# A change to a kernel

A Trainium2 kernel in raw Bass. Each change is traced through the code before it is run; then its result is given, and at the end why.

## The inputs

From the reference program:

~~~python
kernel_name = 'mk_adj_ffn_d1_adj_r2_7d1583'
~~~

The reference program's inputs, by name, type and shape:

~~~text
x: float32 [2048, 256]
adj: int32 [2048, 2048]
nodemask: int32 [2048]
L0_gnn_h_target: float32 [2048, 256]
L0_gnn_ln1_scale: float32 [256]
L0_gnn_ln1_bias: float32 [256]
L0_gnn_Wq: float32 [256, 256]
L0_gnn_bq: float32 [256]
L0_gnn_Wk: float32 [256, 256]
L0_gnn_bk: float32 [256]
L0_gnn_Wv: float32 [256, 256]
L0_gnn_bv: float32 [256]
L0_gnn_Wo: float32 [256, 256]
L0_gnn_bo: float32 [256]
L0_gnn_ln2_scale: float32 [256]
L0_gnn_ln2_bias: float32 [256]
L0_gnn_W1: float32 [256, 1024]
L0_gnn_W2: float32 [1024, 256]
L0_ffn_gate_w: float32 [8, 256]
L0_ffn_w1: float32 [8, 256, 1024]
L0_ffn_b1: float32 [8, 1024]
L0_ffn_w2: float32 [8, 1024, 256]
L0_ffn_b2: float32 [8, 256]
~~~

## The kernel

This version passes the check below. Parts that the changes do not touch are left out, as marked.

~~~python
from contextlib import ExitStack
import concourse.bass as bass
import concourse.mybir as mybir
F32 = mybir.dt.float32
F16 = mybir.dt.float16
BF16 = mybir.dt.bfloat16
I32 = mybir.dt.int32
ALU = mybir.AluOpType
ACT = mybir.ActivationFunctionType
AX_X = mybir.AxisListType.X
P = 128
EPS = 1e-5
BIG = 1e30
AHEAD_QK = 3
RING = 4
UNITS = 16
def evacuated_by(k, g):
    return "act" if g in (0, 2) or (g == 1 and k % 4 == 0) else "dve"
def evac_count(engine, it, k, g):
    four = {"act": 9, "dve": 7}[engine]
    within = sum(evacuated_by(kk, gg) == engine
                 for kk in range(k % 4 + 1) for gg in range(4) if (kk, gg) <= (k % 4, g))
    return it * (four * UNITS // 4) + (k // 4) * four + within
def wait(eng, sem, value):
    if not isinstance(value, int) or value > 0:
        eng.wait_ge(sem, value)
def peeled(eng, n):
    def run(body):
        body(0)
        with eng.Fori(1, n) as i:
            body(i)
    return run
def hold(eng, sem, value, passed):
    wait(eng, sem, value)
    eng.sem_inc(passed, 1)
def build(nc, x, adj, nodemask, h_target, ln1_scale, ln1_bias, Wq, bq, Wk, bk, Wv, bv, Wo, bo,
          ln2_scale, ln2_bias, W1, W2, gate_w, w1, b1, w2, b2, out):
    N, D = x.shape
    H, HD = 8, D // 8
    NT = N // P
    ND = D // P
    F = W1.shape[1]
    NF = F // P
    E, NFE = w1.shape[0], w1.shape[2] // P
    CAP = -(-5 * N // (4 * E))
    SLOTS = E * CAP
    ROWS = [P, P, CAP - 2 * P]
    NG = 4
    GT = NT // NG
    GW = GT * P
    ROUNDS = NT * H // UNITS
    HG = 4
    SCALE = 1.0 / float(HD) ** 0.5
    FAR = float(1 << 20)
    assert GW == 512 and NT == 16 and 4 * HD == P and UNITS == 2 * H
    slots_in = nc.dram_tensor("slots_in", (SLOTS, D), F32, kind="Internal").ap()
    slots_out = nc.dram_tensor("slots_out", (SLOTS, D), F32, kind="Internal").ap()
    with ExitStack() as ctx:
        def sb(name, shape, dt=F32):
            return ctx.enter_context(nc.sbuf_tensor(name, shape, dt))
        def sem(name):
            return ctx.enter_context(nc.semaphore(name))
        ps = ctx.enter_context(nc.psum_tensor("ps", [P, 8, 512], F32))
        xn = sb("xn", [P, NT, D])
# ... lines 65 to 68 left out
        wqkvo = sb("wqkvo", [P, 4, ND, D])
# ... lines 70 to 73 left out
        ident = sb("ident", [P, P])
        fold = sb("fold", [P, HD])
        before = sb("before", [P, P])
# ... lines 77 to 99 left out
        def view(arena, at, words, dt=F32):
            a = arena[:, at:at + words]
            return a if dt == F32 else a.bitcast(dt)
# ... lines 103 to 114 left out
        ctxT = view(keys_q_arena, 6144, 1024).rearrange("p (k n) -> p k n", k=ND)
# ... lines 116 to 125 left out
        chosen_in, chosen_out = (view(work, 1824 + 8 * i, 8).rearrange("p (t k) -> p t k", t=GT) for i in range(2))
        chunk_sel, sel_before = (view(work, 1840 + 8 * i, 8) for i in range(2))
        top, total, inv = (view(work, 1856 + 16 * i, 16) for i in range(3))
        weight = [view(work, 1904 + 16 * i, 16) for i in range(2)]
# ... lines 130 to 138 left out
        eout = [view(keys_q_arena, 9856 + 768 * i, 768).rearrange("p (j d) -> p j d", j=3) for i in range(2)]
        got = [xn, ht]
        x_in = [sem(f"x_in{g}") for g in range(NG)]
        ht_in = [sem(f"ht_in{g}") for g in range(NG)]
        w_in, small_in, rows_in, mask_row_in, mask_row_ready, zero_done = map(
            sem, ("w_in", "small_in", "rows_in", "mask_row_in", "mask_row_ready", "zero_done"))
        consts, gp_step, zeros_set = map(sem, ("consts", "gp_step", "zeros_set"))
        ln_step, sqrt_done = sem("ln_step"), sem("sqrt_done")
        prep_dve, prep_pe = sem("prep_dve"), sem("prep_pe")
        norm_step, residual_step = sem("norm_step"), sem("residual_step")
        turned1, turned1_out, proj_psum, f_out, hi_out, lo_out = map(
            sem, ("turned1", "turned1_out", "proj_psum", "f_out", "hi_out", "lo_out"))
        v_psum, v_out = sem("v_psum"), sem("v_out")
        stacked = [sem(f"stacked{hq}") for hq in range(4)]
        adj_in, mask_ready, mask_used = sem("adj_in"), sem("mask_ready"), sem("mask_used")
        scores, masked = sem("scores"), sem("masked")
        exp_done, turned = sem("exp_done"), sem("turned")
        pool_passed, dve_passed = sem("pool_passed"), sem("dve_passed")
        evac = {"act": sem("evac_act"), "dve": sem("evac_dve")}
        pv_done, part_out, folded = sem("pv_done"), sem("part_out"), sem("folded")
        rinv_done, ctx_ready = sem("rinv_done"), sem("ctx_ready")
        w1_in, w2_in, x2_in = sem("w1_in"), sem("w2_in"), sem("x2_in")
        cxT_psum, cxT_out, wo_psum, attn_step, u_ready = map(
            sem, ("cxT_psum", "cxT_out", "wo_psum", "attn_step", "u_ready"))
        uT_psum, uT_out, h_psum, h_out, y_psum, y_out, xn3_ready = map(
            sem, ("uT_psum", "uT_out", "h_psum", "h_out", "y_psum", "y_out", "xn3_ready"))
        n3T_psum, n3T_out, gate_psum, gate_out = map(sem, ("n3T_psum", "n3T_out", "gate_psum", "gate_out"))
        ln2_step, ln3_step, sqrt2, sqrt3 = map(sem, ("ln2_step", "ln3_step", "sqrt2", "sqrt3"))
        rank_step, sel_ready, pos_psum, pos_out, slot_step = map(
            sem, ("rank_step", "sel_ready", "pos_psum", "pos_out", "slot_step"))
        weight_step, gate_exp = sem("weight_step"), sem("gate_exp")
        routed, scattered = sem("routed"), sem("scattered")
        ew_in, xin_in, b2_in, eo_stored = ([sem(f"{name}{i}") for i in range(2)]
                                           for name in ("ew_in", "xin_in", "b2_in", "eo_stored"))
        xinT_psum, xinT_out, eh_psum, eh_out, eo_psum, eo_out, b1_ready = map(
            sem, ("xinT_psum", "xinT_out", "eh_psum", "eh_out", "eo_psum", "eo_out", "b1_ready"))
        gathered = [sem(f"gathered{g}") for g in range(NG)]
        mixed, mix_step, stored = sem("mixed"), sem("mix_step"), sem("stored")
        def moments(v, n, st, base, ln_step=ln_step):
            m, a, b, ve, r = mean[:, 0:n], tmpa[:, 0:n], tmpb[:, 0:n], vare[:, 0:n], rstd[:, 0:n]
            v.tensor_tensor(m, st[:, :, 1], st[:, :, 4], ALU.add).then_inc(ln_step, 1)
            v.tensor_tensor(a, st[:, :, 1], st[:, :, 4], ALU.subtract).then_inc(ln_step, 1)
            v.tensor_tensor(b, st[:, :, 2], st[:, :, 5], ALU.add).then_inc(ln_step, 1)
            v.wait_ge(ln_step, base + 3)
            v.tensor_scalar(m, m, 0.5, None, ALU.mult).then_inc(ln_step, 1)
            v.scalar_tensor_tensor(out=ve, in0=a, scalar=0.25, in1=a, op0=ALU.mult, op1=ALU.mult).then_inc(ln_step, 1)
            v.wait_ge(ln_step, base + 5)
            v.scalar_tensor_tensor(out=a, in0=b, scalar=1.0 / D, in1=ve, op0=ALU.mult, op1=ALU.add).then_inc(ln_step, 1)
            v.wait_ge(ln_step, base + 6)
            v.tensor_scalar(ve, a, EPS, None, ALU.add).then_inc(ln_step, 1)
# ... lines 189 to 201 left out
        LN_STEPS = 12
        LN_CHUNK = GT + LN_STEPS
        A_STEPS = 10
        RANK_STEPS, SLOT_STEPS = 5, 13
        STACKS = 16 * 4 * 4
        NORM1 = NT + LN_STEPS
        def rounds(eng, body, n=ROUNDS):
            body(0, True, False)
            with eng.Fori(1, n - 1) as it:
                body(it, False, False)
            body(n - 1, False, True)
        block = ctx.enter_context(nc.Block())
        @block.sync
        def _(sp):
            def load_tiles(dst, src, arrived, g):
                sp.dma_start(dst[:, g * GT:(g + 1) * GT, :],
                             src[g * GW:(g + 1) * GW, :].rearrange("(j p) d -> p j d", p=P)).then_inc(arrived[g], 16)
            for g in range(NG):
                load_tiles(ht, h_target, ht_in, g)
# ... lines 221 to 225 left out
            for i, w in enumerate((Wq, Wk, Wv, Wo)):
                sp.dma_start(wqkvo[:, i, :, :], w.rearrange("(k p) n -> p k n", p=P)).then_inc(w_in, 16)
            for g in range(NG):
                load_tiles(xn, x, x_in, g)
            sp.dma_start(mask_row.bitcast(I32), nodemask.partition_broadcast(P)).then_inc(mask_row_in, 16)
            for i, r in enumerate((ln1_scale, ln1_bias, bv, bo, ln2_scale, ln2_bias)):
# ... lines 232 to 239 left out
            def stack(dst, parts, hq, tokens):
                for slot, part in enumerate(parts):
                    sp.dma_start(dst[HD * slot:HD * (slot + 1), hq:H:4, tokens],
                                 split[part][HD * hq:HD * (hq + 1), :, tokens]).then_inc(stacked[hq], 16)
            for n in range(4):
                dst, parts = ((qst, (0, 0, 1, 1)), (kst, (2, 3, 2, 3)))[n // 2]
                tokens = slice((n % 2) * N // 2, (n % 2 + 1) * N // 2)
                sp.wait_ge(lo_out, 2 * ND * (n + 1))
                for hq in range(4):
                    for slot, part in enumerate(parts):
                        sp.dma_start(dst[HD * slot:HD * (slot + 1), hq:H:4, tokens],
                                     split[part][HD * hq:HD * (hq + 1), :, tokens]).then_inc(stacked[hq], 16)
            sp.dma_start(w1_sb[:, :, :], W1.rearrange("(k p) n -> p k n", p=P)).then_inc(w1_in, 16)
            with sp.Fori(2, NT) as t:
                sp.wait_ge(mask_ready, t)
                sp.dma_start(adj_sb[:, :], adj[bass.ds(t * P, P), :]).then_inc(adj_in, 16)
            sp.wait_ge(ctx_ready, NT)
            sp.dma_start(x2[:, :, :], x.rearrange("(t p) d -> p t d", p=P)).then_inc(x2_in, 16)
            sp.dma_start(w2_sb[:, :, :], W2.rearrange("(k p) n -> p k n", p=P)).then_inc(w2_in, 16)
            def load_weights(e, i):
                sp.dma_start(ew1[i], w1[bass.ds(e, 1), :, :].rearrange("e (k p) f -> p (e k) f", p=P)).then_inc(ew_in[i], 16)
                sp.dma_start(ew2[i], w2[bass.ds(e, 1), :, :].rearrange("e (k p) f -> p (e k) f", p=P)).then_inc(ew_in[i], 16)
                sp.dma_start(b2_row[i], b2[bass.ds(e, 1), :].rearrange("e d -> (e d)").partition_broadcast(P)).then_inc(b2_in[i], 16)
            def load_rows(e, i):
                sp.dma_start(xin[i][:, 0:2, :],
                             slots_in[bass.ds(e * CAP, 2 * P), :].rearrange("(j p) d -> p j d", p=P)).then_inc(xin_in[i], 16)
                sp.dma_start(xin[i][0:ROWS[2], 2, :],
                             slots_in[bass.ds(e * CAP + 2 * P, ROWS[2]), :]).then_inc(xin_in[i], 16)
            load_weights(0, 0)
            load_weights(1, 1)
            sp.wait_ge(scattered, 16 * 2 * NT)
            load_rows(0, 0)
            load_rows(1, 1)
            def store_rows(e, i):
                sp.dma_start(slots_out[bass.ds(e * CAP, 2 * P), :].rearrange("(j p) d -> p j d", p=P),
                             eout[i][:, 0:2, :]).then_inc(eo_stored[i], 16)
                sp.dma_start(slots_out[bass.ds(e * CAP + 2 * P, ROWS[2]), :],
                             eout[i][0:ROWS[2], 2, :]).then_inc(eo_stored[i], 16)
            with sp.Fori(1, E // 2) as pair:
                for i in range(2):
                    sp.wait_ge(eo_out, 4 * pair + 2 * i - 2)
                    load_weights(pair * 2 + i, i)
                    load_rows(pair * 2 + i, i)
                    store_rows(pair * 2 + i - 2, i)
            for i in range(2):
                sp.wait_ge(eo_out, 2 * (E - 2 + i + 1))
                store_rows(E - 2 + i, i)
            with sp.Fori(0, NG) as g:
                sp.wait_ge(mixed, GT * g + GT)
                sp.dma_start(out[bass.ds(g * GW, GW), :].rearrange("(j p) d -> p j d", p=P),
                             x2[:, bass.ds(g * GT, GT), :]).then_inc(stored, 16)
            sp.wait_ge(stored, 16 * NG)
        @block.gpsimd
        def _(pool):
            pool.memset(mask_sb[1][:, :], 0.0).then_inc(zeros_set, 1)
            for k in range(2):
                pool.memset(choice[:, k, :], float(k)).then_inc(consts, 1)
            pool.memset(ident[:, :], 0.0).then_inc(gp_step, 1)
            pool.memset(fold[:, :], 0.0).then_inc(gp_step, 1)
            pool.memset(before[:, :], 1.0).then_inc(gp_step, 1)
# ... lines 300 to 303 left out
            pool.wait_ge(gp_step, 4)
            pool.affine_select(out=ident[:, :], in_=ident[:, :], compare_op=ALU.not_equal, fill=1.0,
                               base=0, pattern=[[-1, P]], channel_multiplier=1).then_inc(consts, 1)
            pool.affine_select(out=before[:, :], in_=before[:, :], compare_op=ALU.is_gt, fill=0.0,
# ... lines 308 to 334 left out
            with pool.Fori(1, NT // 2) as pair:
                for m in range(2):
                    pool.wait_ge(adj_in, 32 * pair + 16 * m + 16)
                    hold(pool, mask_used, 2 * pair + m - 1, pool_passed)
                    pool.tensor_scalar(mask_sb[m][:, :], adj_sb[:, :], 0.0, BIG, ALU.is_equal, ALU.mult)\
# ... lines 340 to 357 left out
        def _(act):
            def first_root(i):
                act.wait_ge(ln_step, i * NORM1 + NT + 7)
                act.activation(sdev[:, 0:NT], vare[:, 0:NT], ACT.Sqrt).then_inc(sqrt_done, 1)
            def turned_group(n):
                act.wait_ge(turned1, n + 1)
                for c in range(ND):
                    act.activation(turned_c[n % 2][:, c, :], ps[:, 2 * (n % 2) + c, :], ACT.Identity,
                                   scale=cols[:, 2, c:c + 1], bias=cols[:, 3, c:c + 1]).then_inc(turned1_out, 1)
            def high_parts(n):
                g, of_keys = n % NG, n // NG
                act.wait_ge(f_out, n + 1)
                for c in range(ND):
                    bias = cols[:, 1 if of_keys else 4, c:c + 1]
                    act.activation(split[2 * of_keys][:, c, g * GW:(g + 1) * GW], masked_c[n % 2][:, c, :],
                                   ACT.Identity, bias=bias).then_inc(hi_out, 1)
# ... lines 374 to 389 left out
            def exponentials(it, k, half):
                n, s = it * UNITS + k, k % UNITS
                if half == 0:
                    wait(act, masked, 2 * n + 2)
                    if s % H == 0:
                        wait(act, ctx_ready, it * 2 + k // H - 1)
                part = logits[s % RING][:, half * 1024:(half + 1) * 1024]
                act.activation(part, part, ACT.Exp, bias=least[:, 1, s:s + 1], scale=-1.0,
                               accum_out=rowsum[:, half, s:s + 1]).then_inc(exp_done, 1)
            def copy_out(it, k, g):
                n = it * UNITS + k
                if g == 0:
                    wait(act, pv_done, n - 1)
                wait(act, turned, 4 * n + g + 1)
                act.activation(probsT[k % 2][:, g * 512:(g + 1) * 512], ps[:, 4 + g % 2, :], ACT.Copy)\
                   .then_inc(evac["act"], 1)
            def partial_contexts(it, k):
                G = it * (UNITS // HG) + (k - 5) // HG
                wait(act, pv_done, G * HG + HG)
                wait(act, folded, G)
                act.activation(ctx_part, ps[:, 6, :], ACT.Copy).then_inc(part_out, 1)
            def act_round(it, first, last):
                for k in range(UNITS):
                    if k % HG == 1 and not (first and k < 5):
                        partial_contexts(it, k)
                    for g in range(4):
                        if evacuated_by(k, g) == "act":
                            copy_out(it, k, g)
                        if g % 2 == 1 and not (last and k + 2 >= UNITS):
                            exponentials(it, k + 2, g // 2)
            for k in range(2):
                for half in range(2):
                    exponentials(0, k, half)
            for hq in range(4):
                act.wait_ge(stacked[hq], STACKS)
            rounds(act, act_round)
            partial_contexts(ROUNDS, 1)
            def turned_contexts(c):
                act.wait_ge(cxT_psum, c + 1)
                act.activation(ctxT[:, :, :], ps[:, 0:2, :], ACT.Copy).then_inc(cxT_out, 1)
            def root_of_norm(c, ln_step, root):
                act.wait_ge(ln_step, c * LN_CHUNK + GT + 7)
                act.activation(sdev[:, 0:GT], vare[:, 0:GT], ACT.Sqrt).then_inc(root, 1)
            def turned_norm3(c):
                act.wait_ge(n3T_psum, c + 1)
                act.activation(xn3T[:, :, :], ps[:, 0:2, :], ACT.Copy).then_inc(n3T_out, 1)
            turned_contexts(0)
            root_of_norm(0, ln2_step, sqrt2)
            for c in range(NG):
                act.wait_ge(uT_psum, c + 1)
                act.activation(uT[:, :, :], ps[:, 0:2, :], ACT.Copy).then_inc(uT_out, 1)
                for f in range(NF):
                    act.wait_ge(h_psum, c * NF + f + 1)
                    act.activation(hid[:, f, :], ps[:, 4 + (f + 2) % 4, :], ACT.Gelu_apprx_tanh).then_inc(h_out, 1)
                    if f == 1 and c:
                        root_of_norm(c - 1, ln3_step, sqrt3)
                    if f == 3 and c < NG - 1:
                        turned_contexts(c + 1)
                if c:
                    turned_norm3(c - 1)
                if c < NG - 1:
                    root_of_norm(c + 1, ln2_step, sqrt2)
            root_of_norm(NG - 1, ln3_step, sqrt3)
            turned_norm3(NG - 1)
            act.wait_ge(weight_step, 2)
            act.activation(ex, z, ACT.Exp).then_inc(gate_exp, 1)
            with act.Fori(0, E // 2) as pair:
                for i in range(2):
                    act.wait_ge(xinT_psum, pair * 2 + i + 1)
                    act.activation(xinT[:, :, :], ps[:, 0:2, 0:CAP], ACT.Copy).then_inc(xinT_out, 1)
                    act.wait_ge(b1_ready, pair * 2 + i + 1)
                    for f in range(NFE):
                        act.wait_ge(eh_psum, (pair * 2 + i) * NFE + f + 1)
                        act.activation(ehid[i][:, f, :], ps[:, 2 + f % 4, 0:CAP], ACT.Gelu,
                                       bias=b1_e[i][:, f:f + 1]).then_inc(eh_out, 1)
        @block.vector
        def _(v):
            def row_stats(rows, arrived, count):
                for t in range(NT):
                    if arrived and t % GT == 0:
                        v.wait_ge(arrived[t // GT], 16)
                    v.bn_stats(stats[:, t, :], rows[:, t, :]).then_inc(ln_step, 1)
                v.wait_ge(ln_step, count + NT)
            def norm_rows(rows, g):
                for t in range(g * GT, (g + 1) * GT):
                    v.tensor_scalar(rows[:, t, :], rows[:, t, :], mean[:, t:t + 1], rstd[:, t:t + 1],
                                    ALU.subtract, ALU.mult).then_inc(norm_step, 1)
            def mask_group(n):
                g, bank = n % NG, 4 if n >= NG else 4 + 2 * (n % 2)
                if n == 0:
                    v.wait_ge(mask_row_ready, 1)
                v.wait_ge(proj_psum, n + 1)
                wait(v, lo_out, ND * (n - 1))
                v.tensor_tensor(masked_c[n % 2], ps[:, bank:bank + 2, :],
                                mask_row[:, g * GW:(g + 1) * GW].unsqueeze(1).broadcast_to((P, ND, GW)),
                                ALU.mult).then_inc(f_out, 1)
            def low_parts(n):
                g, of_keys = n % NG, n // NG
                v.wait_ge(f_out, n + 1)
                v.wait_ge(hi_out, ND * n + ND)
                for c in range(ND):
                    bias = cols[:, 1 if of_keys else 4, c:c + 1]
                    v.scalar_tensor_tensor(out=split[2 * of_keys + 1][:, c, g * GW:(g + 1) * GW],
                                           in0=masked_c[n % 2][:, c, :], scalar=bias,
                                           in1=split[2 * of_keys][:, c, g * GW:(g + 1) * GW],
                                           op0=ALU.add, op1=ALU.subtract).then_inc(lo_out, 1)
            def masked_values(g):
                v.wait_ge(v_psum, g + 1)
                for j in range(GT):
                    t = g * GT + j
                    v.scalar_tensor_tensor(out=vals[:, t, :], in0=ps[:, 6 + j // 2, (j % 2) * D:(j % 2 + 1) * D],
                                           scalar=nmask[:, t:t + 1], in1=rows_sb[:, 2, :],
                                           op0=ALU.mult, op1=ALU.add).then_inc(v_out, 1)
# ... lines 503 to 516 left out
            v.wait_ge(w_in, 16 * 4)
            v.tensor_scalar(wqkvo[:, 0, :, :], wqkvo[:, 0, :, :], -SCALE, None, ALU.mult).then_inc(prep_dve, 1)
            row_stats(xn, x_in, NORM1)
            v.wait_ge(norm_step, NT)
# ... lines 521 to 545 left out
            def mask_and_reduce(it, k, half):
                n, s = it * UNITS + k, k % UNITS
                if half == 0:
                    wait(v, turned, 4 * (n - RING) + 4)
                    if s % H == 0:
                        wait(v, mask_ready, it * 2 + k // H + 1)
                else:
                    wait(v, masked, 2 * n + 1)
                hold(v, scores, 2 * n + half + 1, dve_passed)
                view3 = (lambda a: a[:, half * 1024:(half + 1) * 1024].rearrange("p (b n) -> p b n", b=2))
                v.tensor_tensor_reduce(
                    out=view3(logits[s % RING]), in0=ps[:, 2 * half:2 * half + 2, :],
                    in1=view3(mask_sb[s // H]), scale=1.0, scalar=3.0e38 if half == 0 else least[:, 0, s:s + 1],
                    op0=ALU.add, op1=ALU.min, accum_out=least[:, half, s:s + 1]).then_inc(masked, 1)
            def copy_out(it, k, g):
                n = it * UNITS + k
                wait(v, pv_done, n - 1)
                wait(v, turned, 4 * n + g + 1)
                v.tensor_copy(probsT[k % 2][:, g * 512:(g + 1) * 512], ps[:, 4 + g % 2, :]).then_inc(evac["dve"], 1)
            def normalise(it, k):
                t, par = it * 2 + (k - 11) // H, ((k - 11) // H) % 2
                wait(v, folded, 2 * t + 2)
                wait(v, exp_done, 2 * (8 * t + 8))
                v.tensor_tensor(rows2[:, par, :], rowsum[:, 0, par * H:par * H + H],
                                rowsum[:, 1, par * H:par * H + H], ALU.add).then_inc(rinv_done, 1)
                wait(v, rinv_done, 2 * t + 1)
                v.reciprocal(rinv[:, par, :], rows2[:, par, :]).then_inc(rinv_done, 1)
                wait(v, rinv_done, 2 * t + 2)
                dst = xn[:, bass.ds(t, 1), :] if not isinstance(t, int) else xn[:, t:t + 1, :]
                v.tensor_tensor(dst.rearrange("p a (h d) -> p (a h) d", h=H),
                                ps[:, 7, 0:D].rearrange("p (h d) -> p h d", h=H),
                                rinv[:, par, :].unsqueeze(2).broadcast_to((P, H, HD)), ALU.mult).then_inc(ctx_ready, 1)
            def dve_round(it, first, last):
                for k in range(UNITS):
                    ahead = not (last and k + AHEAD_QK >= UNITS)
                    for half in range(2):
                        if evacuated_by(k, 2 * half + 1) == "dve":
                            copy_out(it, k, 2 * half + 1)
                        if ahead:
                            mask_and_reduce(it, k + AHEAD_QK, half)
                    if (k + AHEAD_QK) % H == H - 1 and ahead:
                        wait(v, masked, 2 * (it * UNITS + k + AHEAD_QK) + 2)
                        v.sem_inc(mask_used, 1)
                    if k % H == 3 and not (first and k < 11):
                        normalise(it, k)
            for k in range(AHEAD_QK):
                if k == 2:
                    for hq in range(4):
                        v.wait_ge(stacked[hq], STACKS)
                for half in range(2):
                    mask_and_reduce(0, k, half)
            rounds(v, dve_round)
            normalise(ROUNDS, 3)
            v.memset(sel_before, 0.0).then_inc(slot_step, 1)
            row = lambda i: rows_sb[:, i, :].unsqueeze(1).broadcast_to((P, GT, D))
            tiles = lambda c: slice(c * GT, (c + 1) * GT)
            def attention_residual(c):
                step, base = c * A_STEPS, c * LN_CHUNK
                nm = nmask[:, tiles(c)].unsqueeze(2).broadcast_to((P, GT, D))
                wait(v, attn_step, step)
                v.wait_ge(wo_psum, c + 1)
                v.tensor_tensor(u_c, ps[:, 2:4, :].rearrange("p b (j d) -> p (b j) d", j=2), row(3), ALU.add)\
                    .then_inc(attn_step, 1)
                v.wait_ge(attn_step, step + 1)
                v.tensor_tensor(u_c, u_c, nm, ALU.mult).then_inc(attn_step, 1)
                v.wait_ge(attn_step, step + 2)
                v.tensor_tensor(u_c, u_c, ht[:, tiles(c), :], ALU.add).then_inc(attn_step, 1)
                v.wait_ge(attn_step, step + 3)
                for j in range(GT):
                    v.bn_stats(stats[:, j, :], u_c[:, j, :]).then_inc(ln2_step, 1)
                v.wait_ge(ln2_step, base + GT)
                moments(v, GT, stats[:, 0:GT, :], base + GT, ln2_step)
                inverse_root(v, GT, base + GT, sqrt2, c + 1, ln2_step)
                for j in range(GT):
                    v.tensor_scalar(u_c[:, j, :], u_c[:, j, :], mean[:, j:j + 1], rstd[:, j:j + 1],
                                    ALU.subtract, ALU.mult).then_inc(attn_step, 1)
                v.wait_ge(attn_step, step + 7)
                v.tensor_tensor(u_c, u_c, row(4), ALU.mult).then_inc(attn_step, 1)
                v.wait_ge(attn_step, step + 8)
                v.tensor_tensor(u_c, u_c, row(5), ALU.add).then_inc(attn_step, 1)
                v.wait_ge(attn_step, step + 9)
                v.tensor_tensor(u_c, u_c, nm, ALU.mult).then_inc(u_ready, 1)
                if c == 0:
                    v.wait_ge(x2_in, 16)
                v.wait_ge(u_ready, c + 1)
                v.tensor_tensor(x2[:, tiles(c), :], x2[:, tiles(c), :], u_c, ALU.add).then_inc(attn_step, 1)
            def ffn_residual(c):
                base = c * LN_CHUNK
                v.wait_ge(attn_step, (c + 1) * A_STEPS)
                v.wait_ge(y_psum, c + 1)
                v.tensor_tensor(x2[:, tiles(c), :], ps[:, 4:6, :].rearrange("p b (j d) -> p (b j) d", j=2),
                                x2[:, tiles(c), :], ALU.add).then_inc(y_out, 1)
                v.wait_ge(y_out, c + 1)
                for j in range(GT):
                    v.bn_stats(stats[:, j, :], x2[:, c * GT + j, :]).then_inc(ln3_step, 1)
                v.wait_ge(ln3_step, base + GT)
                moments(v, GT, stats[:, 0:GT, :], base + GT, ln3_step)
                inverse_root(v, GT, base + GT, sqrt3, c + 1, ln3_step)
                for j in range(GT):
                    v.tensor_scalar(vals[:, c * GT + j, :], x2[:, c * GT + j, :], mean[:, j:j + 1],
                                    rstd[:, j:j + 1], ALU.subtract, ALU.mult).then_inc(xn3_ready, 1)
# ... lines 647 to 664 left out
            def choose_slots(c):
# ... lines 666 to 669 left out
                v.wait_ge(pos_psum, c + 1)
                v.tensor_copy(p, ps[:, 3, 0:GT * E].rearrange("p (j e) -> p j e", j=GT)).then_inc(pos_out, 1)
                v.wait_ge(pos_out, c + 1)
                v.tensor_scalar(from_slot, p, float(CAP - 1), None, ALU.min).then_inc(slot_step, 1)
                v.tensor_scalar(over, p, float(CAP), FAR, ALU.is_ge, ALU.mult).then_inc(slot_step, 1)
                v.tensor_tensor(to_slot, p, start, ALU.add).then_inc(slot_step, 1)
                v.tensor_tensor(pick, per_choice(rank[:, tiles(c), :]), choice[:, :, :].unsqueeze(1).broadcast_to((P, GT, 2, E)),
                                ALU.is_equal).then_inc(slot_step, 1)
                v.tensor_reduce(chunk_sel, sel[:, tiles(c), :].rearrange("p t e -> p e t"), AX_X, ALU.add)\
                    .then_inc(slot_step, 1)
                v.wait_ge(slot_step, step + 5)
                v.tensor_tensor(from_slot, from_slot, start, ALU.add).then_inc(slot_step, 1)
                v.tensor_tensor(to_slot, to_slot, over, ALU.add).then_inc(slot_step, 1)
                v.tensor_tensor(sel_before, sel_before, chunk_sel, ALU.add).then_inc(slot_step, 1)
                v.wait_ge(slot_step, step + 8)
                v.tensor_tensor(prod_in, pick, per_choice(from_slot), ALU.mult).then_inc(slot_step, 1)
                v.tensor_tensor(prod_out, pick, per_choice(to_slot), ALU.mult).then_inc(slot_step, 1)
                v.wait_ge(slot_step, step + 10)
                v.tensor_reduce(chosen_in, prod_in, AX_X, ALU.add).then_inc(slot_step, 1)
                v.tensor_reduce(chosen_out, prod_out, AX_X, ALU.add).then_inc(slot_step, 1)
                v.wait_ge(slot_step, step + 12)
                v.tensor_copy(idx_in[:, tiles(c), :], chosen_in).then_inc(slot_step, 1)
                v.tensor_copy(idx_out[:, tiles(c), :], chosen_out).then_inc(routed, 1)
            attention_residual(0)
            for c in range(NG):
                if c:
                    ffn_residual(c - 1)
                if c > 1:
                    choose_slots(c - 2)
                if c < NG - 1:
                    attention_residual(c + 1)
                if c:
                    rank_experts(c - 1)
            ffn_residual(NG - 1)
            choose_slots(NG - 2)
            rank_experts(NG - 1)
            choose_slots(NG - 1)
            count = [0]
            def link(ins):
                count[0] += 1
                ins.then_inc(weight_step, 1)
                v.wait_ge(weight_step, count[0])
# ... lines 712 to 728 left out
            @peeled(v, E // 2)
            def _(pair):
                for i in range(2):
                    e = pair * 2 + i
                    v.tensor_copy(b1_e[i], b1T[:, bass.ds(e * NFE, NFE)]).then_inc(b1_ready, 1)
                    v.wait_ge(b2_in[i], pair * 16 + 16)
                    wait(v, eo_stored[i], pair * 32)
                    v.wait_ge(eo_psum, e + 1)
                    v.tensor_tensor(eout[i][:, 0:2, :], ps[:, 6, :].rearrange("p (j d) -> p j d", j=2),
                                    b2_row[i].unsqueeze(1).broadcast_to((P, 2, D)), ALU.add).then_inc(eo_out, 1)
                    v.tensor_tensor(eout[i][0:ROWS[2], 2, :], ps[0:ROWS[2], 7, 0:D], b2_row[i][0:ROWS[2], :], ALU.add)\
                        .then_inc(eo_out, 1)
            for t in range(NT):
                if t % GT == 0:
# ... lines 743 to 749 left out
        def _(pe):
            pe.wait_ge(consts, 7)
            pe.wait_ge(gp_step, 8)
            pe.wait_ge(prep_dve, 1)
            pe.transpose(ps[:, 4, 0:NT], nm_f[:, :], ident[0:NT, 0:NT]).then_inc(prep_pe, 1)
            for k in range(ND):
                last = pe.transpose(ps[:, 5, k * E:(k + 1) * E], gw_rows[:, k * P:(k + 1) * P], ident[0:E, 0:E])
            last.then_inc(prep_pe, 1)
            pe.transpose(ps[:, 6, 0:E * NFE], b1_rows[:, :], ident[0:E * NFE, 0:E * NFE]).then_inc(prep_pe, 1)
            def turn_rows_of(src, g, bank, done):
                for k in range(ND):
                    for j in range(GT):
                        last = pe.transpose(ps[:, bank + k, j * P:(j + 1) * P], src[:, g * GT + j, k * P:(k + 1) * P], ident[:, :])
                last.then_inc(done, 1)
            def turn_normed(n):
                src, g = (ht, n) if n < NG else (xn, n - NG)
                pe.wait_ge(norm_step, GT * (n + 1) + (NT if n >= NG else 0))
                wait(pe, turned1_out, ND * (n - 1))
                turn_rows_of(src, g, 2 * (n % 2), turned1)
# ... lines 769 to 799 left out
            def score(it, k, half):
                n, s = it * UNITS + k, k % UNITS
                if isinstance(n, int) and n < 4 and half == 0:
                    pe.wait_ge(stacked[n], STACKS)
                wait(pe, masked, 2 * (n - 1) + half + 1)
                at = (it * 2 + k // H) * P
                q = qst[:, s % H, bass.ds(at, P)] if not isinstance(at, int) else qst[:, s % H, at:at + P]
                for c in range(2):
                    last = pe.matmul(ps[:, 2 * half + c, :], q, kst[:, s % H, (2 * half + c) * 512:(2 * half + c + 1) * 512],
                                     start=True, stop=True)
                last.then_inc(scores, 1)
            def turn(it, k, g):
                n = it * UNITS + k
                if g % 2 == 0:
                    wait(pe, exp_done, 2 * n + 1 + g // 2)
                pk, pg = (k, g - 2) if g >= 2 else (k - 1, g + 2)
                if not (isinstance(n, int) and n == 0 and g < 2):
                    by = evacuated_by(pk, pg)
                    wait(pe, evac[by], evac_count(by, it, pk, pg))
                for b in range(4):
                    s = 4 * g + b
                    last = pe.transpose(ps[:, 4 + g % 2, b * P:(b + 1) * P], logits[k % RING][:, s * P:(s + 1) * P], ident[:, :])
                last.then_inc(turned, 1)
            def contexts(it, k, half):
                n, h = it * UNITS + k, k % H
                if half == 0:
                    for by in ("act", "dve"):
                        wait(pe, evac[by], evac_count(by, it, k, 3))
                    if k % HG == 0:
                        wait(pe, part_out, it * (UNITS // HG) + k // HG)
                for s in range(8 * half, 8 * half + 8):
                    j = s % 4
                    last = pe.matmul(ps[j * HD:(j + 1) * HD, 6, (h % HG) * P:(h % HG + 1) * P],
                                     vals[:, s, h * HD:(h + 1) * HD], probsT[k % 2][:, s * P:(s + 1) * P],
                                     start=(s < 4), stop=(s >= 12))
                if half:
                    last.then_inc(pv_done, 1)
            def fold_parts(it, k):
                G, g2 = it * (UNITS // HG) + (k - 6) // HG, ((k - 6) // HG) % 2
                wait(pe, part_out, G + 1)
                if g2 == 0:
                    wait(pe, ctx_ready, it * 2 + (k - 6) // H)
                for h in range(HG):
                    at = (g2 * HG + h) * HD
                    last = pe.matmul(ps[:, 7, at:at + HD], ctx_part[:, h * P:(h + 1) * P], fold[:, :],
                                     start=True, stop=True)
                last.then_inc(folded, 1)
            def pe_round(it, first, last):
                for k in range(UNITS):
                    for half in range(2):
                        turn(it, k, 2 * half)
                        turn(it, k, 2 * half + 1)
                        if not (first and k == 0):
                            contexts(it, k - 1, half)
                        if not (last and k + AHEAD_QK >= UNITS):
                            score(it, k + AHEAD_QK, half)
                    if k % HG == 2 and not (first and k < 6):
                        fold_parts(it, k)
            pe.wait_ge(v_out, NT)
            for k in range(AHEAD_QK):
                for half in range(2):
                    score(0, k, half)
            rounds(pe, pe_round)
            contexts(ROUNDS, -1, 0)
            contexts(ROUNDS, -1, 1)
            fold_parts(ROUNDS, 2)
            def turn_chunk(src, done):
                for k in range(ND):
                    for j in range(GT):
                        last = pe.transpose(ps[:, k, j * P:(j + 1) * P], src[:, j, k * P:(k + 1) * P], ident[:, :])
                last.then_inc(done, 1)
            def turn_contexts(c):
                turn_chunk(xn[:, c * GT:(c + 1) * GT, :], cxT_psum)
            def project_contexts(c):
                pe.wait_ge(cxT_out, c + 1)
                wait(pe, pos_out, c - 2)
                for j in range(GT):
                    for k in range(ND):
                        last = pe.matmul(ps[:, 2 + j // 2, (j % 2) * D:(j % 2 + 1) * D], ctxT[:, k, j * P:(j + 1) * P],
                                         wqkvo[:, 3, k, :], start=(k == 0), stop=(k == ND - 1))
                last.then_inc(wo_psum, 1)
            def turn_norm3(c):
                pe.wait_ge(xn3_ready, c * GT + GT)
                turn_chunk(vals[:, c * GT:(c + 1) * GT, :], n3T_psum)
            def gate_logits(c):
                pe.wait_ge(n3T_out, c + 1)
                pe.wait_ge(attn_step, min(c + 2, NG - 1) * A_STEPS + 1)
                for j in range(GT):
                    for k in range(ND):
                        last = pe.matmul(ps[:, 2, j * E:(j + 1) * E], xn3T[:, k, j * P:(j + 1) * P], gwT[:, k, :],
                                         start=(k == 0), stop=(k == ND - 1))
                last.then_inc(gate_psum, 1)
            def queue_positions(c):
                pe.wait_ge(sel_ready, c + 1)
                s = sel[:, c * GT:(c + 1) * GT, :]
                pe.matmul(ps[:, 3, 0:GT * E], before[:, :], s, start=True, stop=False)
                for t in range(1, GT):
                    pe.matmul(ps[:, 3, t * E:GT * E].rearrange("p (t e) -> p t e", e=E), ones[:, :],
                              s[:, t - 1:t, :].broadcast_to((P, GT - t, E)), start=False, stop=False)
                pe.matmul(ps[:, 3, 0:GT * E].rearrange("p (t e) -> p t e", e=E), ones[:, :],
                          sel_before.unsqueeze(1).broadcast_to((P, GT, E)), start=False, stop=True).then_inc(pos_psum, 1)
            pe.wait_ge(ctx_ready, NT)
            turn_contexts(0)
            project_contexts(0)
            pe.wait_ge(w1_in, 16)
            for c in range(NG):
                pe.wait_ge(u_ready, c + 1)
                turn_chunk(u_c, uT_psum)
                pe.wait_ge(uT_out, c + 1)
                for f in range(NF):
                    if f == 2:
                        wait(pe, y_out, c)
                    if f > 3:
                        pe.wait_ge(h_out, c * NF + f - 3)
                    for k in range(ND):
                        last = pe.matmul(ps[:, 4 + (f + 2) % 4, :], w1_sb[:, k, f * P:(f + 1) * P], uT[:, k, :],
                                         start=(k == 0), stop=(k == ND - 1))
                    last.then_inc(h_psum, 1)
                    if f == 3 and c < NG - 1:
                        turn_contexts(c + 1)
                    if f == 3 and c > 1:
                        queue_positions(c - 2)
                if c < NG - 1:
                    project_contexts(c + 1)
                if c:
                    turn_norm3(c - 1)
                if c == 0:
                    pe.wait_ge(w2_in, 16)
                pe.wait_ge(h_out, c * NF + NF)
                for j in range(GT):
                    for f in range(NF):
                        last = pe.matmul(ps[:, 4 + j // 2, (j % 2) * D:(j % 2 + 1) * D], hid[:, f, j * P:(j + 1) * P],
                                         w2_sb[:, f, :], start=(f == 0), stop=(f == NF - 1))
                    if j == 1 and c:
                        gate_logits(c - 1)
                last.then_inc(y_psum, 1)
# ... lines 936 to 939 left out
            def turn_rows(e, i):
                pe.wait_ge(xin_in[i], 32 * (e // 2) + 32 if isinstance(e, int) else 16 * (e - i) + 32)
                for k in range(ND):
                    for j, r in enumerate(ROWS):
                        last = pe.transpose(ps[:, k, j * P:j * P + r], xin[i][0:r, j, k * P:(k + 1) * P], ident[0:r, 0:r])
                last.then_inc(xinT_psum, 1)
            def expert_pair(pair, first, final):
                for i in range(2):
                    e = pair * 2 + i
                    pe.wait_ge(ew_in[i], pair * 32 + 32)
                    pe.wait_ge(xinT_out, e + 1)
                    for f in range(NFE):
# ... lines 952 to 958 left out
                    pe.wait_ge(eh_out, e * NFE + NFE)
                    wait(pe, eo_out, 2 * e)
                    for j, r in enumerate(ROWS):
                        dst = ps[:, 6, j * D:(j + 1) * D] if j < 2 else ps[0:r, 7, 0:D]
# ... lines 963 to 968 left out
_INS = ["x", "adj", "nodemask", "L0_gnn_h_target", "L0_gnn_ln1_scale", "L0_gnn_ln1_bias", "L0_gnn_Wq", "L0_gnn_bq",
# ... lines 970 to 972 left out
def kernel(**inputs):
# ... lines 974 to 978 left out
    for name in _INS:
        a = np.ascontiguousarray(inputs[name])
        arrays[f"in_{name}"] = a
        args.append(nc.dram_tensor(f"in_{name}", a.shape, mybir.dt.from_np(a.dtype), kind="ExternalInput").ap())
    out = nc.dram_tensor("out", inputs["x"].shape, F32, kind="ExternalOutput").ap()
# ... lines 984 to 987 left out
~~~

## The check

Each version is built for the chip and then run in the instruction-level simulator with its race detector on. The run must end, and the outputs must be finite and agree with the reference within bounds. A version can fail by a data race, a semaphore race, a deadlock, NaN or inf, wrong values, a read of memory that it has not written, or a refusal by the build. The simulator fills memory that was never written with NaN and refuses most reads of bytes that still belong to an earlier tile. The race detector takes semaphore waits and drains, with what follows from them, as order. Queue order serves between TensorE's matmuls and transposes, except in the row-tile case below; on another engine it does not order a compute instruction's write after an earlier compute instruction's read, whatever the distance. It also counts as data races, when nothing orders them, two engines on one PSUM bank and 32-partition quadrant, reads included; two matmuls from different row tiles of one tiling mode into one bank and quadrant; and two Pool instructions in which different Q7 cores both read or both write the same 16 partitions, the cores being counted from each operand's start partition. A wait on an engine's compute instruction covers its earlier compute instructions. Most reads of SBUF or PSUM bytes last written under another tensor's name are refused, padding included.

## Change 1, to the kernel above

~~~diff
--- before.py
+++ after.py
@@ -153,7 +153,7 @@
         adj_in, mask_ready, mask_used = sem("adj_in"), sem("mask_ready"), sem("mask_used")
         scores, masked = sem("scores"), sem("masked")
         exp_done, turned = sem("exp_done"), sem("turned")
-        pool_passed, dve_passed = sem("pool_passed"), sem("dve_passed")
+        pool_passed, dve_passed, sp_passed = sem("pool_passed"), sem("dve_passed"), sem("sp_passed")
         evac = {"act": sem("evac_act"), "dve": sem("evac_dve")}
         pv_done, part_out, folded = sem("pv_done"), sem("part_out"), sem("folded")
         rinv_done, ctx_ready = sem("rinv_done"), sem("ctx_ready")
@@ -253,7 +253,7 @@
             with sp.Fori(2, NT) as t:
                 sp.wait_ge(mask_ready, t)
                 sp.dma_start(adj_sb[:, :], adj[bass.ds(t * P, P), :]).then_inc(adj_in, 16)
-            sp.wait_ge(ctx_ready, NT)
+            sp.wait_ge(masked, 2 * NT * H)
             sp.dma_start(x2[:, :, :], x.rearrange("(t p) d -> p t d", p=P)).then_inc(x2_in, 16)
             sp.dma_start(w2_sb[:, :, :], W2.rearrange("(k p) n -> p k n", p=P)).then_inc(w2_in, 16)
             def load_weights(e, i):
@@ -265,6 +265,7 @@
                              slots_in[bass.ds(e * CAP, 2 * P), :].rearrange("(j p) d -> p j d", p=P)).then_inc(xin_in[i], 16)
                 sp.dma_start(xin[i][0:ROWS[2], 2, :],
                              slots_in[bass.ds(e * CAP + 2 * P, ROWS[2]), :]).then_inc(xin_in[i], 16)
+            sp.wait_ge(ctx_ready, NT)
             load_weights(0, 0)
             load_weights(1, 1)
             sp.wait_ge(scattered, 16 * 2 * NT)
@@ -277,9 +278,9 @@
                              eout[i][0:ROWS[2], 2, :]).then_inc(eo_stored[i], 16)
             with sp.Fori(1, E // 2) as pair:
                 for i in range(2):
-                    sp.wait_ge(eo_out, 4 * pair + 2 * i - 2)
+                    hold(sp, eo_out, 4 * pair + 2 * i - 2, sp_passed)
+                    load_rows(pair * 2 + i, i)
                     load_weights(pair * 2 + i, i)
-                    load_rows(pair * 2 + i, i)
                     store_rows(pair * 2 + i - 2, i)
             for i in range(2):
                 sp.wait_ge(eo_out, 2 * (E - 2 + i + 1))
@@ -408,8 +409,13 @@
                 wait(act, pv_done, G * HG + HG)
                 wait(act, folded, G)
                 act.activation(ctx_part, ps[:, 6, :], ACT.Copy).then_inc(part_out, 1)
+            def turned_contexts(c):
+                act.wait_ge(cxT_psum, c + 1)
+                act.activation(ctxT[:, :, :], ps[:, 0:2, :], ACT.Copy).then_inc(cxT_out, 1)
             def act_round(it, first, last):
                 for k in range(UNITS):
+                    if last and k == UNITS - 2:
+                        turned_contexts(0)
                     if k % HG == 1 and not (first and k < 5):
                         partial_contexts(it, k)
                     for g in range(4):
@@ -424,16 +430,13 @@
                 act.wait_ge(stacked[hq], STACKS)
             rounds(act, act_round)
             partial_contexts(ROUNDS, 1)
-            def turned_contexts(c):
-                act.wait_ge(cxT_psum, c + 1)
-                act.activation(ctxT[:, :, :], ps[:, 0:2, :], ACT.Copy).then_inc(cxT_out, 1)
             def root_of_norm(c, ln_step, root):
                 act.wait_ge(ln_step, c * LN_CHUNK + GT + 7)
                 act.activation(sdev[:, 0:GT], vare[:, 0:GT], ACT.Sqrt).then_inc(root, 1)
             def turned_norm3(c):
                 act.wait_ge(n3T_psum, c + 1)
                 act.activation(xn3T[:, :, :], ps[:, 0:2, :], ACT.Copy).then_inc(n3T_out, 1)
-            turned_contexts(0)
+            turned_contexts(1)
             root_of_norm(0, ln2_step, sqrt2)
             for c in range(NG):
                 act.wait_ge(uT_psum, c + 1)
@@ -443,7 +446,7 @@
                     act.activation(hid[:, f, :], ps[:, 4 + (f + 2) % 4, :], ACT.Gelu_apprx_tanh).then_inc(h_out, 1)
                     if f == 1 and c:
                         root_of_norm(c - 1, ln3_step, sqrt3)
-                    if f == 3 and c < NG - 1:
+                    if f == 3 and 0 < c < NG - 1:
                         turned_contexts(c + 1)
                 if c:
                     turned_norm3(c - 1)
@@ -595,14 +598,13 @@
                 for half in range(2):
                     mask_and_reduce(0, k, half)
             rounds(v, dve_round)
-            normalise(ROUNDS, 3)
-            v.memset(sel_before, 0.0).then_inc(slot_step, 1)
             row = lambda i: rows_sb[:, i, :].unsqueeze(1).broadcast_to((P, GT, D))
             tiles = lambda c: slice(c * GT, (c + 1) * GT)
             def attention_residual(c):
                 step, base = c * A_STEPS, c * LN_CHUNK
                 nm = nmask[:, tiles(c)].unsqueeze(2).broadcast_to((P, GT, D))
                 wait(v, attn_step, step)
+                wait(v, uT_psum, c)
                 v.wait_ge(wo_psum, c + 1)
                 v.tensor_tensor(u_c, ps[:, 2:4, :].rearrange("p b (j d) -> p (b j) d", j=2), row(3), ALU.add)\
                     .then_inc(attn_step, 1)
@@ -691,6 +693,8 @@
                 v.tensor_copy(idx_in[:, tiles(c), :], chosen_in).then_inc(slot_step, 1)
                 v.tensor_copy(idx_out[:, tiles(c), :], chosen_out).then_inc(routed, 1)
             attention_residual(0)
+            normalise(ROUNDS, 3)
+            v.memset(sel_before, 0.0).then_inc(slot_step, 1)
             for c in range(NG):
                 if c:
                     ffn_residual(c - 1)
@@ -844,6 +848,22 @@
                     last = pe.matmul(ps[:, 7, at:at + HD], ctx_part[:, h * P:(h + 1) * P], fold[:, :],
                                      start=True, stop=True)
                 last.then_inc(folded, 1)
+            def turn_chunk(src, done):
+                for k in range(ND):
+                    for j in range(GT):
+                        last = pe.transpose(ps[:, k, j * P:(j + 1) * P], src[:, j, k * P:(k + 1) * P], ident[:, :])
+                last.then_inc(done, 1)
+            def turn_contexts(c):
+                pe.wait_ge(ctx_ready, GT * c + GT)
+                turn_chunk(xn[:, c * GT:(c + 1) * GT, :], cxT_psum)
+            def project_contexts(c):
+                pe.wait_ge(cxT_out, c + 1)
+                wait(pe, pos_out, c - 2)
+                for j in range(GT):
+                    for k in range(ND):
+                        last = pe.matmul(ps[:, 2 + j // 2, (j % 2) * D:(j % 2 + 1) * D], ctxT[:, k, j * P:(j + 1) * P],
+                                         wqkvo[:, 3, k, :], start=(k == 0), stop=(k == ND - 1))
+                last.then_inc(wo_psum, 1)
             def pe_round(it, first, last):
                 for k in range(UNITS):
                     for half in range(2):
@@ -855,6 +875,11 @@
                             score(it, k + AHEAD_QK, half)
                     if k % HG == 2 and not (first and k < 6):
                         fold_parts(it, k)
+                    if last and k == UNITS - 3:
+                        pe.wait_ge(masked, 2 * NT * H)
+                        turn_contexts(0)
+                    if last and k == UNITS - 2:
+                        project_contexts(0)
             pe.wait_ge(v_out, NT)
             for k in range(AHEAD_QK):
                 for half in range(2):
@@ -863,21 +888,6 @@
             contexts(ROUNDS, -1, 0)
             contexts(ROUNDS, -1, 1)
             fold_parts(ROUNDS, 2)
-            def turn_chunk(src, done):
-                for k in range(ND):
-                    for j in range(GT):
-                        last = pe.transpose(ps[:, k, j * P:(j + 1) * P], src[:, j, k * P:(k + 1) * P], ident[:, :])
-                last.then_inc(done, 1)
-            def turn_contexts(c):
-                turn_chunk(xn[:, c * GT:(c + 1) * GT, :], cxT_psum)
-            def project_contexts(c):
-                pe.wait_ge(cxT_out, c + 1)
-                wait(pe, pos_out, c - 2)
-                for j in range(GT):
-                    for k in range(ND):
-                        last = pe.matmul(ps[:, 2 + j // 2, (j % 2) * D:(j % 2 + 1) * D], ctxT[:, k, j * P:(j + 1) * P],
-                                         wqkvo[:, 3, k, :], start=(k == 0), stop=(k == ND - 1))
-                last.then_inc(wo_psum, 1)
             def turn_norm3(c):
                 pe.wait_ge(xn3_ready, c * GT + GT)
                 turn_chunk(vals[:, c * GT:(c + 1) * GT, :], n3T_psum)
@@ -898,10 +908,11 @@
                               s[:, t - 1:t, :].broadcast_to((P, GT - t, E)), start=False, stop=False)
                 pe.matmul(ps[:, 3, 0:GT * E].rearrange("p (t e) -> p t e", e=E), ones[:, :],
                           sel_before.unsqueeze(1).broadcast_to((P, GT, E)), start=False, stop=True).then_inc(pos_psum, 1)
+            turn_contexts(1)
+            pe.wait_ge(attn_step, 1)
+            project_contexts(1)
+            pe.wait_ge(w1_in, 16)
             pe.wait_ge(ctx_ready, NT)
-            turn_contexts(0)
-            project_contexts(0)
-            pe.wait_ge(w1_in, 16)
             for c in range(NG):
                 pe.wait_ge(u_ready, c + 1)
                 turn_chunk(u_c, uT_psum)
@@ -915,11 +926,11 @@
                         last = pe.matmul(ps[:, 4 + (f + 2) % 4, :], w1_sb[:, k, f * P:(f + 1) * P], uT[:, k, :],
                                          start=(k == 0), stop=(k == ND - 1))
                     last.then_inc(h_psum, 1)
-                    if f == 3 and c < NG - 1:
+                    if f == 3 and 0 < c < NG - 1:
                         turn_contexts(c + 1)
                     if f == 3 and c > 1:
                         queue_positions(c - 2)
-                if c < NG - 1:
+                if 0 < c < NG - 1:
                     project_contexts(c + 1)
                 if c:
                     turn_norm3(c - 1)
~~~

### Trace

**Step 1. Hunks in order.**
- `sp_passed`: one new semaphore.
- SP: the loads of `x2` and `w2_sb` wait `masked >= 2*NT*H` instead of `ctx_ready >= NT`. The `ctx_ready` wait moves ahead of `load_weights(0, 0)`.
- SP expert loop: `hold` replaces the wait, and `load_rows` goes before `load_weights`.
- ACT: `turned_contexts(0)` moves into the last round at k=14, `turned_contexts(1)` follows the rounds, and the f==3 call needs `0 < c`. It touches banks 0-1, `ctxT`, `cxT_psum` and `cxT_out`.
- DVE: `attention_residual` gains `wait(v, uT_psum, c)`. Chunk 0 runs before `normalise(ROUNDS, 3)` and the memset of `sel_before`.
- PE: helpers move up, and `turn_contexts` waits `ctx_ready >= 4c+4`. Chunk 0 is turned after k=13 and projected after k=14. Chunk 1 is turned after `fold_parts(ROUNDS, 2)` and projected behind `attn_step >= 1`. In-loop calls need `0 < c`.

**Step 2. Numbers.** NT=16, H=8, UNITS=16, so ROUNDS=8, the last `it` is 7, and `2*NT*H` is 256. `masked` rises twice per unit over 128 units, to 256. The last increment is DVE's k=12 of the last round (12+3=15). `ctx_ready` rises once per tile. `normalise(7, 11)` is t=14 and gives 15. `normalise(8, 3)` is t=16-1=15 and gives 16.

**Step 3. Can PE, ACT and DVE block each other in the last round?** PE after k=13 waits `masked` 256. DVE reaches it in k=12, whose copies need only turns of units up to 12, and the scores of unit 15 were issued in PE's k=12. Then `turn_contexts(0)` needs `ctx_ready` 4, long met, and raises `cxT_psum` to 1. ACT waits for that at the start of k=14. Its k=13 has already issued `exponentials` for unit 15, which no later PE step lacks. PE's k=14 turns g=0 and g=1. It needs the evacuations of unit 13 (g=2,3), done in ACT's and DVE's k=13, and those of unit 14: g=0, which ACT performs after its copy into `ctxT`, and g=1, done in DVE's k=14. `fold_parts(7, 14)` has G=30. It needs `part_out` 31, from ACT's `partial_contexts` at k=13, and `ctx_ready` 14+1=15, from DVE's k=11, which needs `folded` 30 from PE's k=10. `project_contexts(0)` then finds `cxT_out` 1. No cycle.

**Step 4. After the rounds, with DVE inside `attention_residual(0)`.** `normalise(8, 3)` now sits behind it, so anything needed by chunk 0 that needs `ctx_ready` 16 would hang.
- `wo_psum` 1: PE's k=14, free of it.
- `sqrt2` 1: ACT first does k=15, `partial_contexts(8, 1)` (G=31, `pv_done` 128, `folded` 31) and `turned_contexts(1)`, which needs `cxT_psum` 2.
- PE reaches that after `contexts(8, -1)` and `fold_parts(8, 2)`. There G=31 and g2=(-1)%2=1, so the `ctx_ready` wait is skipped. `turn_contexts(1)` needs 8.
- `x2_in` 16: SP needs `masked` 256 only.
- `root_of_norm(0)` needs `ln2_step` 11, raised by DVE's own statistics and moments.

PE's `attn_step` 1 is DVE's first add. PE then waits `w1_in` and `ctx_ready` 16. DVE reaches the latter after chunk 0 with `folded` 32 and `exp_done` 256 met. The circle does not close.

**Step 5. PSUM banks 0-3.** Unit 15's scores lie there. DVE's reads end with `masked` 256, and PE waits for exactly that before writing banks 0-1. ACT reads 0-1 up to `cxT_out` 1, which `project_contexts(0)` waits for. `turn_contexts(1)` rewrites 0-1 later in PE order, so it is covered. DVE reads banks 2-3 after `wo_psum` 1, and `project_contexts(1)` rewrites them behind `pe.wait_ge(attn_step, 1)`. `turn_chunk(u_c, uT_psum)` rewrites 0-1 after `cxT_out` 2. Meanwhile turns and contexts use banks 4-6 and folds bank 7, so no bank is shared.

**Step 6. Banks 4-7 at the FFN's start.** f=0 writes bank 6, whose last ACT read is covered by `part_out` 32. f=1 writes bank 7, which `normalise(8, 3)` reads on DVE. Here `u_ready` 1 no longer proves that read finished, since it comes before it. The `pe.wait_ge(ctx_ready, NT)` sits before the loop and covers it. Banks 4-5 were released by the evac waits in `contexts(8, -1, 0)`.

**Step 7. `ctxT` and `u_c`.** ACT rewrites `ctxT` for chunk 1 after `cxT_psum` 2. PE issued that after `project_contexts(0)`, and the wait covers earlier PE work. For `u_c`, `wo_psum` 2 now comes before PE reads chunk 0's `u_c`, so it no longer protects `attention_residual(1)`. The new `wait(v, uT_psum, c)` asks for 1, the increment of that very read. For c=2 it asks for 2, also right.

**Step 8. Middle and last trips.** At c=0 nothing is turned or projected. At c=1 `turn_contexts(2)` writes banks 0-1 after `uT_out` 2, and ACT's matching call is at c=1, f=3. `project_contexts(2)` writes 2-3 after `u_ready` 2, later than DVE's read of chunk 1. At c=2 chunk 3 follows `queue_positions(0)`, behind `sel_ready` 1. At c=3 there are no calls. `cxT_psum`, `cxT_out` and `wo_psum` each total 4 on both sides. `gate_logits(0)` asks for `attn_step` 21, the first add of chunk 2, whose `wo_psum` 3 is already issued.

**Step 9. Do the early writes hit live data?** `masked` 256 implies `scores` 256, so `kst` and `qst` have been read. But `logits`, `probsT`, `vals` and `ctx_part` are still in use. `ctxT` lies in `keys_q_arena` at 6144. The views of `x2`, `w2_sb` and `u_c` are left out, so their placement stays open. The NT×D words of `x2` are 4096 if D is 256, and room before 6144 fits, but that is not proof. Expert weights keep `ctx_ready` 16. `normalise` reads `rowsum` after chunk 0 wrote `stats`, `mean`, `rstd` and the temporaries; no printed line shows them sharing bytes.

**Step 10. `xn` and `sel_before`.** Chunks 0 and 1 read tiles 0-7, while the late normalise writes tile 15. Chunk 3 is turned with `ctx_ready` 16. The memset of `sel_before` still precedes every `choose_slots` and `queue_positions(0)`, which follows `sel_ready`. `slot_step` has the same order of increments.

**Step 11. Expert loop.** At pair 1, i=0, `hold` waits `eo_out` 2, so expert 0's PE and DVE work is over before `xin[0]`, the weights and `b2_row[0]` are refilled. Pair 1, i=1 waits 4. The last pair follows the same formula. The swapped DMAs use separate semaphores, `xin_in` 32 per pair and `ew_in` 32 per pair, each awaited in full. The Trainium skill's "DMA: Bandwidth & Descriptors" says only the full increment means the data landed; these waits use it. `store_rows` still follows `eo_out`. `sp_passed` has no waiter, so no wait can be met wrongly. About a hundred semaphores stay below the 256 on the core, of which some are reserved.

**Step 12. Forecast.** No deadlock, bank conflict or stale count follows from the printed lines. The riskiest new access is DVE's chunk-1 write of `u_c`, closed by `wait(v, uT_psum, c)`. Next is PE's bank 7 write, closed by `pe.wait_ge(ctx_ready, NT)`. The remaining doubt is the unprinted placement of `x2`, `w2_sb` and `u_c`; a clash there would be a data race. A pass is expected.

Verdict before the run: it passes the check (chance of passing: 80 in 100).

### Result

The version passed the check.

## Why change 1 passed

A near version failed with a data race:

~~~text
PsumBankConflict: PSUM bank conflict (core 0): PE WRITE(ps) and the earlier DVE READ(ps) both use PSUM bank 7, partitions 0-31, and nothing orders them: the earlier instruction is DVE instruction #989 and engine PE is only synchronized with DVE instructions through #985.
Prior Instruction I-2837 : DVE TensorTensor wait:S[rinv_done]>=32 out=[dt.float32@xn_set+3840:[[4096, 128], [1, 256]]] in=[dt.float32@ps_set+3584:[[4096, 128], [1, 256]], dt.float32@rinv_set+8:[[16, 128], [1, 8], [0, 32]]] op=AluOpType.mult  update:S[ctx_ready]++1
[cut]
~~~

From that version to this one:

~~~diff
--- before.py
+++ after.py
@@ -913,4 +913,5 @@
             project_contexts(1)
             pe.wait_ge(w1_in, 16)
+            pe.wait_ge(ctx_ready, NT)
             for c in range(NG):
                 pe.wait_ge(u_ready, c + 1)
~~~

The easiest place to break is PSUM bank 7 at the start of the FFN. The change runs `attention_residual(0)` before `normalise(ROUNDS, 3)`, which reads `ps[:, 7, 0:D]`. PE's `f == 1` matmul writes bank 4 + (1+2)%4 = 7. Its waits on `u_ready` 1 and `uT_out` 1 reach DVE only up to chunk 0's `u_ready` instruction, which now precedes that read.

The near version lacks only `pe.wait_ge(ctx_ready, NT)` before the loop. Its message names DVE #989, a multiply that waits `rinv_done` 32 and raises `ctx_ready`: `normalise(ROUNDS, 3)` with t=15. PE is synchronized through #985, likely the `u_ready` multiply, since the `x2` add, the row-sum add and the reciprocal fit between. The message does not name the PE write; it is likely the `f == 1` matmul.

With the line, PE waits for the sixteenth `ctx_ready`, raised by that read itself. In the original, `normalise` came first and PE waited for 16 before `turn_contexts(0)`.

The deciding rule is that a PE write and a DVE read of one bank and quadrant need an order. The message applies it. The skill page on PSUM says such an overlap in time raises `PSUM_COLLISION` on trn2. The near version was not run on a chip.

The trace in hindsight. The forecast was right. Step 6 decided it: `u_ready` 1 no longer proves the bank 7 read finished, and the `ctx_ready` wait covers it. One statement of step 8 is false. Step 8 says "At c=2 chunk 3 follows `queue_positions(0)`"; in the code `turn_contexts(3)` comes before it, and only `project_contexts(3)` comes after, behind `pos_out` 1. The other counts recomputed hold: `masked` 256, G=31, `attn_step` 21. Step 9 left the placement of `x2`, `w2_sb`, `u_c` and the statistics buffers open, on left-out lines; the pass settles in the simulator that no clash was found.

To carry over. When a consumer's PSUM read is moved behind work that another engine already waits for, check that the next writer of that bank is ordered after the read, for instance by a wait on the read's own increment; an earlier one from the same engine does not cover it.
